# A change to a kernel

A Trainium2 kernel in raw Bass. Each change is traced through the code before it is run; then its result is given, and at the end why.

## The inputs

From the reference program:

~~~python
kernel_name = 'mk_recurrent_d1_jaxref_r4_5c8bf4'
~~~

The reference program's inputs, by name, type and shape:

~~~text
L0_attn_x: float32 [8, 512, 256]
L0_attn_W1q: float32 [256, 256]
L0_attn_b1q: float32 [256]
L0_attn_W2q: float32 [256, 256]
L0_attn_b2q: float32 [256]
L0_attn_W1k: float32 [256, 256]
L0_attn_b1k: float32 [256]
L0_attn_W2k: float32 [256, 256]
L0_attn_b2k: float32 [256]
L0_attn_W1v: float32 [256, 256]
L0_attn_b1v: float32 [256]
L0_attn_W2v: float32 [256, 256]
L0_attn_b2v: float32 [256]
L0_attn_ln_w: float32 [256]
L0_attn_ln_b: float32 [256]
L0_ffn_W1: float32 [1024, 256]
L0_ffn_b1: float32 [1024]
L0_ffn_W2: float32 [256, 1024]
L0_ffn_b2: float32 [256]
~~~

## The kernel

This version passes the check below.

~~~python
import concourse.bass as bass
from concourse import mybir
from contextlib import ExitStack
FP32 = mybir.dt.float32
FP32R = mybir.dt.float32r
ALU = mybir.AluOpType
ACT = mybir.ActivationFunctionType
P = 128
B, T, C = 8, 512, 256
F = 4 * C
TT = T // P
CK = C // P
FT = F // P
EPS = 1e-5
INV_SCALE = 1.0 / float((C * T) ** 0.5)
FULL = (("hi", "hi"), ("lo", "hi"), ("hi", "lo"))
AT_L1, AT_F1, AT_K, AT_V, AT_D, AT_Y0, AT_S, AT_Y1, AT_O = 0, 6, 14, 16, 18, 19, 20, 24, 28
FILLS, BANKS = 32, 8
AT_NONE = (26, 27)
AT_X0 = 2
S_COLS = [T - j * P for j in range(TT)]
S_AT = [sum(S_COLS[:j]) for j in range(TT)]
COL_B1, COL_B2, COL_F1 = 0, 6, 10
ROW_B2V, ROW_F2, ROW_LNW, ROW_LNB = range(4)
WARM_UP = 9
def gated_block(nc, x, x_t, x_norm_rows, w_qkv, w1t, w2t, cols, rows, out):
    ctx = ExitStack()
    with ctx:
        def sb(name, shape, dt=FP32):
            return ctx.enter_context(nc.sbuf_tensor(name, shape, dt))
        def sem(name):
            return ctx.enter_context(nc.semaphore(name))
        ident = sb("ident", [P, P])
        ones = sb("ones", [P, P])
        ones_r = sb("ones_r", [P, P], FP32R)
        causal = sb("causal", [P, P])
        neg_half = sb("neg_half", [P, TT])
        col = sb("col", [P, 18])
        row = sb("row", [P, 4, C])
        w = {"hi": sb("w_hi", [P, 5, CK, C], FP32R), "lo": sb("w_lo", [P, 5, CK, C], FP32R)}
        z_bias = sb("z_bias", [P, CK])
        d_weight = sb("d_weight", [P, CK])
        d_const = sb("d_const", [P, 1])
        w1q = sb("w1q", [P, CK, F], FP32R)
        w2q = sb("w2q", [P, FT, C], FP32R)
        abs_sum = sb("abs_sum", [P, 2])
        thr = sb("thr", [P, 2])
        neg_thr = sb("neg_thr", [P, 2])
        x_all = sb("x_all", [P, B, TT, C])
        xn = sb("xn", [P, TT, C])
        y = sb("y", [P, TT, C])
        gw = sb("gw", [P, TT, C])
        v32 = sb("v32", [P, TT, C])
        v = {"hi": sb("v_hi", [P, TT, C], FP32R), "lo": sb("v_lo", [P, TT, C], FP32R)}
        x_stats = sb("x_stats", [P, TT, 6])
        x_part = sb("x_part", [P, 4, TT])
        x_norm = sb("x_norm", [P, 2, TT])
        x_mean, x_rstd = x_norm[:, 0], x_norm[:, 1]
        x_var = sb("x_var", [P, TT])
        o_stats = sb("o_stats", [P, TT, 6])
        o_part = sb("o_part", [P, 4, TT])
        o_mean = sb("o_mean", [P, TT])
        o_var = sb("o_var", [P, TT])
        o_rstd = sb("o_rstd", [P, TT])
        xT32 = y[:].rearrange("p t c -> p (t c)").rearrange("p (k t) -> p k t", k=CK)
        x_norm_all = xn[:].rearrange("p t c -> p (t c)")
        x_mean_all, x_rstd_all = (x_norm_all.rearrange("q (p n t) -> q n t p", n=2, t=TT)[:, n] for n in range(2))
        xT = {"hi": sb("xT_hi", [P, CK, T], FP32R), "lo": sb("xT_lo", [P, CK, T], FP32R)}
        raw_qkv = sb("raw_qkv", [P, 6, CK, C])
        g = {"hi": sb("g_hi", [P, 6, T], FP32R), "lo": sb("g_lo", [P, 6, T], FP32R)}
        r = {"hi": sb("r_hi", [P, FT, T], FP32R), "lo": sb("r_lo", [P, FT, T], FP32R)}
        z = {"hi": sb("z_hi", [P, CK, T], FP32R), "lo": sb("z_lo", [P, CK, T], FP32R)}
        e32 = sb("e32", [P, T])
        e = {"hi": sb("e_hi", [P, T], FP32R), "lo": sb("e_lo", [P, T], FP32R)}
        d = sb("d", [P, TT])
        s32 = sb("s32", [P, sum(S_COLS)])
        s = {"hi": sb("s_hi", [P, sum(S_COLS)], FP32R), "lo": sb("s_lo", [P, sum(S_COLS)], FP32R)}
        bank = [ctx.enter_context(nc.psum_tensor(f"bank{n}", [P, T], FP32)) for n in range(BANKS)]
        GAMMA = (bank[4][:, 0:1], bank[5][:, 0:1])
        FOLD_Z, FOLD_DW, FOLD_D = bank[7][:, 0:CK], bank[7][:, CK:2 * CK], bank[7][:, 2 * CK:2 * CK + 1]
        RAW1, RAW2 = B - 4, B - 2
        raw1 = x_all[:, RAW1:RAW1 + 2].rearrange("p a t c -> p (a t c)")
        raw2 = x_all[:, RAW2:RAW2 + 2].rearrange("p a t c -> p (a t c)")
        flags = s32[:, 0:F]
        abs_out = r["lo"][:, 0:4].rearrange("p a t -> p (a t)")
        x0_loaded = [sem(f"x0_loaded{h}") for h in range(2)]
        x_loaded, cols_loaded, rows_loaded = sem("x_loaded"), sem("cols_loaded"), sem("rows_loaded")
        qkv_loaded = [sem(f"qkv_loaded{n}") for n in range(6)]
        raw1_loaded, raw2_loaded = sem("raw1_loaded"), sem("raw2_loaded")
        ident_zero, consts_made, causal_filled = sem("ident_zero"), sem("consts_made"), sem("causal_filled")
        ones_rounded = sem("ones_rounded")
        w_hi_made, w_split, w2v_hi_made, w2v_split = (
            sem("w_hi_made"), sem("w_split"), sem("w2v_hi_made"), sem("w2v_split"))
        folded, fold_hi_made, fold_read = sem("folded"), sem("fold_hi_made"), sem("fold_read")
        abs_summed, gamma_summed, thr_made = sem("abs_summed"), sem("gamma_summed"), sem("thr_made")
        flags_made, w1_quantized, w2_quantized = sem("flags_made"), sem("w1_quantized"), sem("w2_quantized")
        x_stats_made, x_var_made, x_rstd_made, xn_made = (
            sem("x_stats_made"), sem("x_var_made"), sem("x_rstd_made"), sem("xn_made"))
        xT_summed, l1_summed, f1_summed, z_summed, d_summed, v_summed, y_summed, s_summed, o_summed = (
            sem(n) for n in ("xT_summed", "l1_summed", "f1_summed", "z_summed", "d_summed", "v_summed", "y_summed",
                             "s_summed", "o_summed"))
        l1_whole, f1_whole = sem("l1_whole"), sem("f1_whole")
        d_read, v_read, y_read, s_read, o_read = (
            sem(n) for n in ("d_read", "v_read", "y_read", "s_read", "o_read"))
        xT_loaded, x_norm_stored, x_norm_loaded = sem("xT_loaded"), sem("x_norm_stored"), sem("x_norm_loaded")
        xT_centred, xT_normalised = sem("xT_centred"), sem("xT_normalised")
        xT_hi_made, xT_split = sem("xT_hi_made"), sem("xT_split")
        g_split, r_split = sem("g_split"), sem("r_split")
        e_half, e_made, e_hi_made, e_split = sem("e_half"), sem("e_made"), sem("e_hi_made"), sem("e_split")
        z_hi_made, z_split = sem("z_hi_made"), sem("z_split")
        v_hi_made, v_split = sem("v_hi_made"), sem("v_split")
        s_hi_made, s_split = sem("s_hi_made"), sem("s_split")
        silu_made, gw_made, last_gw_made, gb_part, gb_made = (
            sem("silu_made"), sem("gw_made"), sem("last_gw_made"), sem("gb_part"), sem("gb_made"))
        o_stats_made, o_var_made, o_rstd_made = sem("o_stats_made"), sem("o_var_made"), sem("o_rstd_made")
        out_made, stored = sem("out_made"), sem("stored")
        STAGES = ((AT_L1, 6, g_split, 6, 0), (AT_F1, FT, r_split, FT, 0), (AT_K, 2, z_split, 2, 0),
                  (AT_V, 2, v_read, 2, 0), (AT_D, 1, d_read, TT, TT - 1), (AT_Y0, 1, y_read, 3, 0),
                  (AT_S, TT, s_read, TT, 0), (AT_Y1, 2, y_read, 3, 1),
                  (AT_O, TT, o_read, TT, 0))
        def reading_of(at):
            if at in AT_NONE:
                at -= BANKS
            for first, fills, read, per_batch, before in STAGES:
                if first <= at < first + fills:
                    return read, per_batch, before + at - first + 1
        block = ctx.enter_context(nc.Block())
        @block.sync
        def _(sp):
            def load_x(b):
                sp.dma_start(x_all[:, b], x[b].rearrange("(t p) c -> p t c", p=P)).then_inc(x_loaded, 16)
            def load_square(n):
                sp.dma_start(raw_qkv[:, n], w_qkv[n].rearrange("(k p) c -> p k c", p=P)).then_inc(qkv_loaded[n], 16)
            sp.dma_start(x_all[:, 0, 0:2], x[0, 0:2 * P].rearrange("(t p) c -> p t c", p=P)).then_inc(x0_loaded[0], 16)
            load_square(3)
            load_square(4)
            load_square(0)
            load_square(1)
            sp.dma_start(raw1.rearrange("p (k f) -> p k f", k=CK),
                         w1t.rearrange("(k p) f -> p k f", p=P)).then_inc(raw1_loaded, 16)
            load_square(2)
            sp.dma_start(raw2.rearrange("p (f c) -> p f c", f=FT),
                         w2t.rearrange("(f p) c -> p f c", p=P)).then_inc(raw2_loaded, 16)
            load_square(5)
            for b in range(1, RAW1):
                if b > 1:
                    sp.wait_ge(x_loaded, 16 * b - 16)
                load_x(b)
            def load_xT(b):
                sp.dma_start(xT32, x_t[b].rearrange("(k p) t -> p k t", p=P)).then_inc(xT_loaded, 16)
            def spread_x_norm(b):
                sp.wait_ge(x_rstd_made, b + 1)
                sp.dma_start(x_norm_rows[b], x_norm[:]).then_inc(x_norm_stored, 16)
                sp.wait_ge(x_norm_stored, 16 * b)
                sp.dma_start(x_norm_all, x_norm_rows[b].rearrange("(o p) n t -> o (p n t)", o=1).broadcast_to((P, 2 * T))
                             ).then_inc(x_norm_loaded, 16)
            load_xT(1)
            sp.wait_ge(xT_summed, CK)
            spread_x_norm(1)
            sp.wait_ge(w1_quantized, 2)
            sp.wait_ge(w2_quantized, 2)
            with sp.Fori(RAW1, B) as b:
                sp.wait_ge(x_loaded, 16 * b - 16)
                load_x(b)
            def store(b, t, tiles, ready):
                sp.wait_ge(out_made, ready)
                sp.dma_start(out[b, t * P:(t + tiles) * P].rearrange("(t p) c -> p t c", p=P),
                             x_all[:, b, t:t + tiles]).then_inc(stored, 16)
            with sp.Fori(1, B - 1) as i:
                sp.wait_ge(gb_made, 2 * i)
                load_xT(i + 1)
                store(i - 1, 0, 2, 2 * i - 1)
                store(i - 1, 2, 2, 2 * i)
                spread_x_norm(i + 1)
            store(B - 2, 0, 2, 2 * B - 3)
            store(B - 2, 2, 2, 2 * B - 2)
            store(B - 1, 0, 2, 2 * B - 1)
            store(B - 1, 2, 1, 2 * B)
            store(B - 1, 3, 1, 2 * B + 1)
            sp.wait_ge(stored, 16 * (2 * B + 1))
        @block.gpsimd
        def _(pool):
            nc.gpsimd.memset(ident[:], 0.0).then_inc(ident_zero, 1)
            nc.gpsimd.memset(neg_half[:], -0.5).then_inc(consts_made, 1)
            pool.wait_ge(ident_zero, 1)
            nc.gpsimd.affine_select(out=ident[:], in_=ident[:], compare_op=ALU.not_equal, fill=1.0, base=0,
                                    pattern=[[-1, P]], channel_multiplier=1).then_inc(consts_made, 1)
            nc.gpsimd.memset(ones[:], 1.0).then_inc(consts_made, 1)
            nc.gpsimd.memset(causal[:], INV_SCALE).then_inc(causal_filled, 1)
            pool.wait_ge(causal_filled, 1)
            nc.gpsimd.affine_select(out=causal[:], in_=causal[:], compare_op=ALU.is_ge, fill=0.0, base=0,
                                    pattern=[[1, P]], channel_multiplier=-1).then_inc(consts_made, 1)
            def x_rstd_of(b):
                pool.wait_ge(x_var_made, b + 1)
                nc.gpsimd.tensor_tensor(x_rstd, x_var[:], neg_half[:], ALU.pow).then_inc(x_rstd_made, 1)
            pool.wait_ge(consts_made, 4)
            x_rstd_of(0)
            pool.wait_ge(qkv_loaded[5], 16)
            nc.gpsimd.tensor_copy(w["hi"][:, 4], raw_qkv[:, 5]).then_inc(w2v_hi_made, 1)
            pool.wait_ge(w2v_hi_made, 1)
            nc.gpsimd.tensor_tensor(w["lo"][:, 4], raw_qkv[:, 5], w["hi"][:, 4].bitcast(FP32),
                                    ALU.subtract).then_inc(w2v_split, 1)
            def xT_normalise(b):
                pool.wait_ge(xT_loaded, 16 * b)
                pool.wait_ge(x_norm_loaded, 16 * b)
                for k in range(CK):
                    half = xT32[:, k].rearrange("q (t p) -> q t p", t=TT)
                    nc.gpsimd.tensor_tensor(half, half, x_mean_all, ALU.subtract).then_inc(xT_centred, 1)
                    pool.wait_ge(xT_centred, CK * (b - 1) + k + 1)
                    nc.gpsimd.tensor_tensor(half, half, x_rstd_all, ALU.mult).then_inc(xT_normalised, 1)
            def batch(i, last=False):
                if not last:
                    x_rstd_of(i + 1)
                    xT_normalise(i + 1)
                pool.wait_ge(v_hi_made, i + 1)
                nc.gpsimd.tensor_tensor(v["lo"][:], v32[:], v["hi"][:].bitcast(FP32),
                                        ALU.subtract).then_inc(v_split, 1)
                def offset(t, tiles, n, gate):
                    part = slice(t, t + tiles)
                    pool.wait_ge(*gate)
                    nc.gpsimd.tensor_tensor(y[:, part], y[:, part], row[:, ROW_LNB:ROW_LNB + 1].broadcast_to((P, tiles, C)),
                                            ALU.mult).then_inc(gb_part, 1)
                    pool.wait_ge(gb_part, 2 * i + n)
                    nc.gpsimd.tensor_tensor(x_all[:, i, part], x_all[:, i, part], y[:, part],
                                            ALU.add).then_inc(gb_made, 1)
                def o_rstd_of(h):
                    half = slice(2 * h, 2 * h + 2)
                    pool.wait_ge(o_var_made, 2 * i + h + 1)
                    nc.gpsimd.tensor_tensor(o_rstd[:, half], o_var[:, half], neg_half[:, half],
                                            ALU.pow).then_inc(o_rstd_made, 1)
                if last:
                    pool.wait_ge(silu_made, 2 * i + 1)
                    nc.gpsimd.tensor_tensor(gw[:, 0:2], y[:, 0:2], row[:, ROW_LNW:ROW_LNW + 1].broadcast_to((P, 2, C)),
                                            ALU.mult).then_inc(last_gw_made, 1)
                    offset(0, 2, 1, (last_gw_made, 1))
                    offset(2, 1, 2, (gw_made, 2 * i + 1))
                    o_rstd_of(0)
                    offset(3, 1, 3, (gw_made, 2 * i + 2))
                else:
                    offset(0, 2, 1, (gw_made, 2 * i + 1))
                    offset(2, 2, 2, (gw_made, 2 * i + 2))
                    o_rstd_of(0)
                o_rstd_of(1)
            pool.wait_ge(rows_loaded, 16)
            batch(0)
            with pool.Fori(1, B - 1) as i:
                batch(i)
            batch(B - 1, last=True)
        @block.scalar
        def _(act):
            act.dma_start(x_all[:, 0, 2:4], x[0, 2 * P:T].rearrange("(t p) c -> p t c", p=P)).then_inc(x0_loaded[1], 16)
            act.dma_start(col[:], cols).then_inc(cols_loaded, 16)
            def weight_hi(n, raw):
                act.wait_ge(qkv_loaded[raw], 16)
                nc.scalar.copy(w["hi"][:, n], raw_qkv[:, raw]).then_inc(w_hi_made, 1)
            def abs_sum_of(n, raw, loaded):
                act.wait_ge(loaded, 16)
                if n:
                    act.wait_ge(abs_summed, n)
                nc.scalar.activation(abs_out, raw, ACT.Abs, accum_out=abs_sum[:, n:n + 1]).then_inc(abs_summed, 1)
            def xT_hi(b):
                act.wait_ge(f1_summed, 8 * b)
                for k in range(CK):
                    act.wait_ge(xT_normalised, CK * (b - 1) + k + 1)
                    nc.scalar.copy(xT["hi"][:, k], xT32[:, k]).then_inc(xT_hi_made, 1)
            weight_hi(0, 0)
            weight_hi(1, 1)
            act.dma_start(row[:], rows.rearrange("(o r) c -> o r c", o=1).broadcast_to((P, 4, C))).then_inc(rows_loaded, 16)
            for k in range(CK):
                act.wait_ge(xT_summed, k + 1)
                nc.scalar.copy(xT["hi"][:, k], bank[AT_X0 + k][:]).then_inc(xT_hi_made, 1)
            act.wait_ge(folded, 1)
            nc.scalar.copy(w["hi"][:, 3].rearrange("p k c -> p (k c)"), bank[6][:]).then_inc(fold_hi_made, 1)
            abs_sum_of(0, raw1, raw1_loaded)
            weight_hi(2, 2)
            act.wait_ge(cols_loaded, 16)
            def batch(i, first=False, last=False):
                for m in range(6):
                    act.wait_ge(l1_summed, 6 * i + m + 1)
                    b1 = col[:, COL_B1 + m:COL_B1 + m + 1]
                    pre = bank[(AT_L1 + m) % BANKS]
                    nc.scalar.activation(g["hi"][:, m], pre[:], ACT.Gelu, bias=b1)
                    nc.scalar.activation(pre[:], pre[:], ACT.Gelu, bias=b1).then_inc(l1_whole, 1)
                    if first and m == 2:
                        abs_sum_of(1, raw2, raw2_loaded)
                for f in range(FT):
                    act.wait_ge(f1_summed, 8 * i + f + 1)
                    if first and f == 0:
                        act.wait_ge(abs_summed, 2)
                    b1 = col[:, COL_F1 + f:COL_F1 + f + 1]
                    pre = bank[(AT_F1 + f) % BANKS]
                    nc.scalar.activation(r["hi"][:, f], pre[:], ACT.Relu, bias=b1)
                    nc.scalar.activation(pre[:], pre[:], ACT.Relu, bias=b1).then_inc(f1_whole, 1)
                if first:
                    act.wait_ge(fold_read, 1)
                for k in range(CK):
                    act.wait_ge(z_summed, 2 * i + k + 1)
                    nc.scalar.activation(z["hi"][:, k], bank[(AT_K + k) % BANKS][:], ACT.Identity,
                                         bias=z_bias[:, k:k + 1]).then_inc(z_hi_made, 1)
                if not last:
                    xT_hi(i + 1)
                act.wait_ge(v_read, 2 * i + 2)
                nc.scalar.copy(v["hi"][:], v32[:]).then_inc(v_hi_made, 1)
                def silu(t, tiles, ready):
                    act.wait_ge(y_read, ready)
                    nc.scalar.activation(y[:, t:t + tiles], y[:, t:t + tiles], ACT.Silu).then_inc(silu_made, 1)
                silu(0, 2, 3 * i + 1)
                for j in range(TT):
                    act.wait_ge(s_read, 4 * i + j + 1)
                    at = slice(S_AT[j], S_AT[j] + S_COLS[j])
                    nc.scalar.copy(s["hi"][:, at], s32[:, at]).then_inc(s_hi_made, 1)
                if not last:
                    silu(2, 2, 3 * i + 3)
                else:
                    silu(2, 1, 3 * i + 2)
                    silu(3, 1, 3 * i + 3)
            batch(0, first=True)
            with act.Fori(1, B - 1) as i:
                batch(i)
            batch(B - 1, last=True)
        @block.vector
        def _(dve):
            STEPS = TT + 5
            HALF_STEPS = 2 + 5
            def aggregate(stats, part, mean, var, steps, ready, made, tiles=slice(0, TT)):
                even_mean, even_sq, odd_mean, odd_sq = (stats[:, tiles, n] for n in (1, 2, 4, 5))
                part, mean, var = part[:, :, tiles], mean[:, tiles], var[:, tiles]
                dve.wait_ge(steps, ready)
                nc.vector.tensor_tensor(part[:, 0], even_mean, odd_mean, ALU.add).then_inc(steps, 1)
                nc.vector.tensor_tensor(part[:, 1], even_mean, odd_mean, ALU.subtract).then_inc(steps, 1)
                nc.vector.scalar_tensor_tensor(part[:, 2], even_sq, C * EPS, odd_sq, ALU.add, ALU.add).then_inc(steps, 1)
                dve.wait_ge(steps, ready + 3)
                nc.vector.tensor_scalar(mean, part[:, 0], 0.5, None, ALU.mult).then_inc(steps, 1)
                nc.vector.scalar_tensor_tensor(part[:, 3], part[:, 1], 0.25, part[:, 1], ALU.mult, ALU.mult).then_inc(steps, 1)
                dve.wait_ge(steps, ready + 5)
                nc.vector.scalar_tensor_tensor(var, part[:, 2], 1.0 / C, part[:, 3], ALU.mult, ALU.add).then_inc(made, 1)
            def x_statistics(b, first=False, second=False):
                if not first:
                    dve.wait_ge(x_loaded, 16 * b)
                    if not second:
                        dve.wait_ge(x_norm_stored, 16 * b - 16)
                for t in range(TT):
                    if first and t % 2 == 0:
                        dve.wait_ge(x0_loaded[t // 2], 16)
                    nc.vector.bn_stats(x_stats[:, t], x_all[:, b, t]).then_inc(x_stats_made, 1)
                aggregate(x_stats, x_part, x_mean, x_var, x_stats_made, STEPS * b + TT, x_var_made)
            def x_normalise0():
                dve.wait_ge(x_rstd_made, 1)
                for t in range(TT):
                    nc.vector.tensor_scalar(xn[:, t], x_all[:, 0, t], x_mean[:, t:t + 1], x_rstd[:, t:t + 1],
                                            ALU.subtract, ALU.mult).then_inc(xn_made, 1)
            def xT_lo(b, src):
                for k in range(CK):
                    dve.wait_ge(xT_hi_made, 2 * b + k + 1)
                    nc.vector.tensor_tensor(xT["lo"][:, k], src[k], xT["hi"][:, k].bitcast(FP32),
                                            ALU.subtract).then_inc(xT_split, 1)
            x_statistics(0, first=True)
            x_normalise0()
            def split_weight(n):
                dve.wait_ge(w_hi_made, n + 1)
                nc.vector.tensor_tensor(w["lo"][:, n], raw_qkv[:, n], w["hi"][:, n].bitcast(FP32),
                                        ALU.subtract).then_inc(w_split, 1)
            split_weight(0)
            split_weight(1)
            xT_lo(0, [bank[AT_X0 + k][:] for k in range(CK)])
            dve.wait_ge(consts_made, 4)
            nc.vector.tensor_copy(ones_r[:], ones[:]).then_inc(ones_rounded, 1)
            def thresholds(n, total):
                dve.wait_ge(gamma_summed, n + 1)
                nc.vector.tensor_scalar(thr[:, n:n + 1], total, 0.5 / (C * F), 0.5 * EPS,
                                        ALU.mult, ALU.add).then_inc(thr_made, 1)
                nc.vector.tensor_scalar(neg_thr[:, n:n + 1], total, -0.5 / (C * F), -0.5 * EPS,
                                        ALU.mult, ALU.add).then_inc(thr_made, 1)
            def quantise(n, raw, quant, done):
                dve.wait_ge(thr_made, 2 * n + 2)
                for h in range(2):
                    part = slice(h * F, (h + 1) * F)
                    if n or h:
                        dve.wait_ge(done if h else w1_quantized, 1 if h else 2)
                    nc.vector.tensor_scalar(flags, raw[:, part], neg_thr[:, n:n + 1], None,
                                            ALU.is_lt).then_inc(flags_made, 1)
                    dve.wait_ge(flags_made, 2 * n + h + 1)
                    nc.vector.scalar_tensor_tensor(quant[:, part], raw[:, part], thr[:, n:n + 1], flags,
                                                   ALU.is_gt, ALU.subtract).then_inc(done, 1)
            dve.wait_ge(fold_hi_made, 1)
            nc.vector.tensor_tensor(w["lo"][:, 3].rearrange("p k c -> p (k c)"), bank[6][:],
                                    w["hi"][:, 3].rearrange("p k c -> p (k c)").bitcast(FP32),
                                    ALU.subtract).then_inc(fold_read, 1)
            split_weight(2)
            thresholds(0, GAMMA[0])
            quantise(0, raw1, w1q[:].rearrange("p a b -> p (a b)"), w1_quantized)
            dve.wait_ge(folded, 2)
            nc.vector.tensor_copy(z_bias[:], FOLD_Z)
            nc.vector.tensor_copy(d_const[:], FOLD_D)
            nc.vector.tensor_copy(d_weight[:], FOLD_DW).then_inc(fold_read, 1)
            dve.wait_ge(rows_loaded, 16)
            dve.wait_ge(cols_loaded, 16)
            def batch(i, first=False, last=False):
                if not (first or last):
                    x_statistics(i + 1)
                def g_lo(m):
                    dve.wait_ge(l1_whole, 6 * i + m + 1)
                    nc.vector.tensor_tensor(g["lo"][:, m], bank[(AT_L1 + m) % BANKS][:], g["hi"][:, m].bitcast(FP32),
                                            ALU.subtract).then_inc(g_split, 1)
                g_lo(0)
                g_lo(1)
                if first:
                    dve.wait_ge(fold_read, 2)
                dve.wait_ge(l1_whole, 6 * i + 3)
                nc.vector.tensor_scalar(e32[:], bank[(AT_L1 + 2) % BANKS][:], d_weight[:, 0:1], None,
                                        ALU.mult).then_inc(e_half, 1)
                g_lo(2)
                dve.wait_ge(l1_whole, 6 * i + 4)
                dve.wait_ge(e_half, i + 1)
                nc.vector.scalar_tensor_tensor(e32[:], bank[(AT_L1 + 3) % BANKS][:], d_weight[:, 1:2], e32[:],
                                               ALU.mult, ALU.add).then_inc(e_made, 1)
                g_lo(3)
                g_lo(4)
                g_lo(5)
                if first:
                    x_statistics(1, second=True)
                dve.wait_ge(e_made, i + 1)
                nc.vector.tensor_copy(e["hi"][:], e32[:]).then_inc(e_hi_made, 1)
                dve.wait_ge(e_hi_made, i + 1)
                nc.vector.tensor_tensor(e["lo"][:], e32[:], e["hi"][:].bitcast(FP32), ALU.subtract).then_inc(e_split, 1)
                if first:
                    thresholds(1, GAMMA[1])
                    quantise(1, raw2, w2q[:].rearrange("p a b -> p (a b)"), w2_quantized)
                for f in range(FT):
                    dve.wait_ge(f1_whole, 8 * i + f + 1)
                    nc.vector.tensor_tensor(r["lo"][:, f], bank[(AT_F1 + f) % BANKS][:], r["hi"][:, f].bitcast(FP32),
                                            ALU.subtract).then_inc(r_split, 1)
                for k in range(CK):
                    dve.wait_ge(z_hi_made, 2 * i + k + 1)
                    nc.vector.scalar_tensor_tensor(z["lo"][:, k], bank[(AT_K + k) % BANKS][:], z_bias[:, k:k + 1],
                                                   z["hi"][:, k].bitcast(FP32), ALU.add, ALU.subtract).then_inc(z_split, 1)
                for n in range(2):
                    dve.wait_ge(v_summed, 2 * i + n + 1)
                    nc.vector.tensor_tensor(v32[:, 2 * n:2 * n + 2],
                                            bank[(AT_V + n) % BANKS][:].rearrange("p (t c) -> p t c", t=2),
                                            row[:, ROW_B2V:ROW_B2V + 1].broadcast_to((P, 2, C)),
                                            ALU.add).then_inc(v_read, 1)
                def y_bias(at, t, tiles, ready):
                    dve.wait_ge(y_summed, ready)
                    nc.vector.tensor_tensor(y[:, t:t + tiles],
                                            bank[at % BANKS][:, 0:tiles * C].rearrange("p (t c) -> p t c", t=tiles),
                                            row[:, ROW_F2:ROW_F2 + 1].broadcast_to((P, tiles, C)),
                                            ALU.add).then_inc(y_read, 1)
                def gate(t, tiles, n):
                    part = slice(t, t + tiles)
                    dve.wait_ge(silu_made, 2 * i + n)
                    nc.vector.tensor_tensor(gw[:, part], y[:, part], row[:, ROW_LNW:ROW_LNW + 1].broadcast_to((P, tiles, C)),
                                            ALU.mult).then_inc(gw_made, 1)
                if not last:
                    xT_lo(i + 1, [xT32[:, k] for k in range(CK)])
                dve.wait_ge(d_summed, i + 1)
                for t in range(TT):
                    at = slice(t * P, (t + 1) * P)
                    nc.vector.scalar_tensor_tensor(e32[:, at], bank[AT_D % BANKS][:, at], d_const[:, 0:1],
                                                   ident[:], ALU.add, ALU.mult, accum_out=d[:, t:t + 1]).then_inc(d_read, 1)
                if not last:
                    dve.wait_ge(xT_split, 2 * i + 4)
                y_bias(AT_Y0, 0, 2, 3 * i + 1)
                dve.wait_ge(d_read, 4 * i + 4)
                def s_scale(j):
                    dve.wait_ge(s_summed, 4 * i + j + 1)
                    src = bank[(AT_S + j) % BANKS]
                    last_op = nc.vector.scalar_tensor_tensor(s32[:, S_AT[j]:S_AT[j] + P], src[:, 0:P], d[:, j:j + 1],
                                                             causal[:], ALU.add, ALU.mult)
                    if S_COLS[j] > P:
                        last_op = nc.vector.tensor_scalar(s32[:, S_AT[j] + P:S_AT[j] + S_COLS[j]], src[:, P:S_COLS[j]],
                                                          d[:, j:j + 1], INV_SCALE, ALU.add, ALU.mult)
                    last_op.then_inc(s_read, 1)
                def s_lo(j):
                    dve.wait_ge(s_hi_made, 4 * i + j + 1)
                    at = slice(S_AT[j], S_AT[j] + S_COLS[j])
                    nc.vector.tensor_tensor(s["lo"][:, at], s32[:, at], s["hi"][:, at].bitcast(FP32),
                                            ALU.subtract).then_inc(s_split, 1)
                s_scale(0)
                for j in range(1, TT):
                    s_scale(j)
                    s_lo(j - 1)
                s_lo(TT - 1)
                if not last:
                    gate(0, 2, 1)
                y_bias(AT_Y1, 2, 1, 3 * i + 2)
                def bn_stats(t):
                    dve.wait_ge(o_summed, 4 * i + t + 1)
                    nc.vector.bn_stats(o_stats[:, t], bank[(AT_O + t) % BANKS][:, 0:C]).then_inc(o_stats_made, 1)
                def centre(tiles):
                    for t in tiles:
                        nc.vector.scalar_tensor_tensor(gw[:, t], bank[(AT_O + t) % BANKS][:, 0:C], o_mean[:, t:t + 1],
                                                       gw[:, t], ALU.subtract, ALU.mult).then_inc(o_read, 1)
                def finish(tiles, rstd, offset):
                    dve.wait_ge(o_rstd_made, 2 * i + rstd)
                    dve.wait_ge(gb_made, 2 * i + offset)
                    dve.wait_ge(o_read, 4 * i + tiles[-1] + 1)
                    for t in tiles:
                        last_op = nc.vector.scalar_tensor_tensor(x_all[:, i, t], gw[:, t], o_rstd[:, t:t + 1],
                                                                 x_all[:, i, t], ALU.mult, ALU.add)
                    last_op.then_inc(out_made, 1)
                def statistics(h):
                    for t in (2 * h, 2 * h + 1):
                        bn_stats(t)
                    aggregate(o_stats, o_part, o_mean, o_var, o_stats_made, HALF_STEPS * (2 * i + h) + 2,
                              o_var_made, slice(2 * h, 2 * h + 2))
                if not last:
                    y_bias(AT_Y1 + 1, 3, 1, 3 * i + 3)
                    gate(2, 2, 2)
                else:
                    gate(2, 1, 2)
                    y_bias(AT_Y1 + 1, 3, 1, 3 * i + 3)
                statistics(0)
                if last:
                    dve.wait_ge(last_gw_made, 1)
                centre((0, 1))
                if not last:
                    statistics(1)
                    centre((2, 3))
                    finish((0, 1), 1, 1)
                    finish((2, 3), 2, 2)
                else:
                    gate(3, 1, 3)
                    finish((0, 1), 1, 1)
                    statistics(1)
                    centre((2, 3))
                    finish((2,), 2, 2)
                    finish((3,), 2, 3)
            batch(0, first=True)
            with dve.Fori(1, B - 1) as i:
                batch(i)
            batch(B - 1, last=True)
        @block.tensor
        def _(pe):
            def claim(i, at, first=False):
                read, per_batch, count = reading_of((at - BANKS) % FILLS)
                if at >= BANKS:
                    pe.wait_ge(read, per_batch * i + count)
                elif not first:
                    pe.wait_ge(read, per_batch * (i - 1) + count)
                return bank[at % BANKS]
            def transpose_x0():
                for t in range(TT):
                    pe.wait_ge(xn_made, t + 1)
                    for k in range(CK):
                        last = nc.tensor.transpose(bank[AT_X0 + k][:, t * P:(t + 1) * P],
                                                   xn[:, t, k * P:(k + 1) * P], ident[:])
                        if t == TT - 1:
                            last.then_inc(xT_summed, 1)
            pe.wait_ge(consts_made, 4)
            for _ in range(WARM_UP):
                nc.tensor.matmul(bank[7][:, 0:P], ones[:], ident[:], start=True, stop=True)
            def split_product(dst, pairs, before_low=None):
                for n, (a, b) in enumerate(pairs):
                    if before_low and n == len(pairs) - CK:
                        pe.wait_ge(*before_low)
                    last = nc.tensor.matmul(dst, a, b, start=(n == 0), stop=(n == len(pairs) - 1))
                return last
            w2qT, w2kT = raw_qkv[:, 3], raw_qkv[:, 4]
            b2q, b2k = col[:, COL_B2:COL_B2 + CK], col[:, COL_B2 + CK:COL_B2 + 2 * CK]
            def fold_weights():
                for n in (3, 4):
                    pe.wait_ge(qkv_loaded[n], 16)
                for n in range(CK):
                    last = split_product(bank[6][:, n * C:(n + 1) * C],
                                         [(w2kT[:, k, n * P:(n + 1) * P], w2qT[:, k]) for k in range(CK)])
                last.then_inc(folded, 1)
            def fold_biases():
                pe.wait_ge(cols_loaded, 16)
                for n in range(CK):
                    split_product(FOLD_DW[:, n:n + 1], [(w2kT[:, k, n * P:(n + 1) * P], b2q[:, k:k + 1])
                                                        for k in range(CK)])
                    split_product(FOLD_Z[:, n:n + 1], [(w2qT[:, k, n * P:(n + 1) * P], b2k[:, k:k + 1])
                                                       for k in range(CK)])
                split_product(FOLD_D, [(b2q[:, k:k + 1].broadcast_to((P, P)), b2k[:, k:k + 1])
                                       for k in range(CK)]).then_inc(folded, 1)
            def sum_partitions(n):
                pe.wait_ge(abs_summed, n + 1)
                nc.tensor.matmul(GAMMA[n], ones[:], abs_sum[:, n:n + 1], start=True, stop=True).then_inc(gamma_summed, 1)
            def ffn_out(i, at, tiles):
                dst = claim(i, at)
                for n, t in enumerate(tiles):
                    last = split_product(dst[:, n * C:(n + 1) * C],
                                         [(r[part][:, f, t * P:(t + 1) * P], w2q[:, f])
                                          for part in ("lo", "hi") for f in range(FT)])
                last.then_inc(y_summed, 1)
            def batch(i, first=False):
                pe.wait_ge(xT_hi_made, 2 * i + 2)
                for m in range(6):
                    if first:
                        pe.wait_ge(w_split, m // 2 + 1)
                    dst = claim(i, AT_L1 + m, first)
                    h = slice((m % 2) * P, (m % 2 + 1) * P)
                    split_product(dst[:], [(w[a][:, m // 2, k, h], xT[b][:, k])
                                           for a, b in FULL for k in range(CK)],
                                  (xT_split, 2 * i + 2) if m == 0 else None).then_inc(l1_summed, 1)
                    if first and m == 1:
                        sum_partitions(0)
                    if first and m == 3:
                        pe.wait_ge(thr_made, 2)
                if first:
                    pe.wait_ge(fold_read, 2)
                    pe.wait_ge(w1_quantized, 2)
                for f in range(FT):
                    if first and f == 4:
                        pe.wait_ge(g_split, 6)
                        sum_partitions(1)
                    if first and f == 7:
                        pe.wait_ge(thr_made, 4)
                    dst = claim(i, AT_F1 + f, first)
                    split_product(dst[:], [(w1q[:, k, f * P:(f + 1) * P], xT[part][:, k])
                                           for part in ("lo", "hi") for k in range(CK)]).then_inc(f1_summed, 1)
                pe.wait_ge(g_split, 6 * i + 4)
                for n in range(CK):
                    dst = claim(i, AT_K + n)
                    h = slice(n * P, (n + 1) * P)
                    split_product(dst[:], [(w[a][:, 3, k, h], g[b][:, 2 + k])
                                           for a, b in FULL for k in range(CK)]).then_inc(z_summed, 1)
                pe.wait_ge(g_split, 6 * i + 6)
                if first:
                    pe.wait_ge(w2v_split, 1)
                for n in range(2):
                    dst = claim(i, AT_V + n)
                    for t in (2 * n, 2 * n + 1):
                        done = split_product(dst[:, (t % 2) * C:(t % 2 + 1) * C],
                                             [(g[a][:, 4 + k, t * P:(t + 1) * P], w[b][:, 4, k])
                                              for a, b in FULL for k in range(CK)])
                    done.then_inc(v_summed, 1)
                if first:
                    pe.wait_ge(ones_rounded, 1)
                pe.wait_ge(e_split, i + 1)
                split_product(claim(i, AT_D)[:], [(ones_r[:], e[part][:]) for part in ("lo", "hi")]).then_inc(d_summed, 1)
                pe.wait_ge(r_split, 8 * i + 8)
                if first:
                    pe.wait_ge(w2_quantized, 2)
                ffn_out(i, AT_Y0, (0, 1))
                pe.wait_ge(z_split, 2 * i + 2)
                for j in range(TT):
                    dst = claim(i, AT_S + j)
                    split_product(dst[:, 0:S_COLS[j]], [(z[a][:, k, j * P:(j + 1) * P], g[b][:, k, j * P:T])
                                                        for a, b in FULL for k in range(CK)]).then_inc(s_summed, 1)
                ffn_out(i, AT_Y1, (2,))
                ffn_out(i, AT_Y1 + 1, (3,))
                pe.wait_ge(v_split, i + 1)
                for t in range(TT):
                    pe.wait_ge(s_split, 4 * i + t + 1)
                    dst = claim(i, AT_O + t)
                    split_product(dst[:, 0:C], [(s[a][:, S_AT[j] + (t - j) * P:S_AT[j] + (t - j + 1) * P], v[b][:, j])
                                                for a, b in FULL for j in range(t + 1)]).then_inc(o_summed, 1)
            fold_weights()
            transpose_x0()
            fold_biases()
            batch(0, first=True)
            with pe.Fori(1, B) as i:
                batch(i)
def kernel(**inputs):
    import numpy as np
    import concourse.bacc as bacc
    from concourse.bass_utils import run_bass_kernel_spmd
    def by_partition(name):
        return np.asarray(inputs[name]).reshape(-1, P).T
    arrays = {"x": np.ascontiguousarray(inputs["L0_attn_x"]),
              "x_t": np.ascontiguousarray(np.swapaxes(inputs["L0_attn_x"], 1, 2))}
    for name in ("W1q", "W1k", "W1v", "W2v"):
        arrays[name] = np.ascontiguousarray(inputs["L0_attn_" + name])
    for name in ("W2q", "W2k"):
        arrays[name] = np.ascontiguousarray(np.asarray(inputs["L0_attn_" + name]).T)
    arrays["w1t"] = np.ascontiguousarray(np.asarray(inputs["L0_ffn_W1"]).T)
    arrays["w2t"] = np.ascontiguousarray(np.asarray(inputs["L0_ffn_W2"]).T)
    arrays["cols"] = np.ascontiguousarray(np.concatenate(
        [by_partition(n) for n in ("L0_attn_b1q", "L0_attn_b1k", "L0_attn_b1v", "L0_attn_b2q", "L0_attn_b2k",
                                   "L0_ffn_b1")], axis=1))
    arrays["rows"] = np.ascontiguousarray(np.stack(
        [np.asarray(inputs[n]) for n in ("L0_attn_b2v", "L0_ffn_b2", "L0_attn_ln_w", "L0_attn_ln_b")]))
    nc = bacc.Bacc("TRN2", target_bir_lowering=False, num_devices=1, dynamic_dma_scratch_size=1024)
    aps = {n: nc.dram_tensor(f"in_{n}", a.shape, FP32, kind="ExternalInput").ap() for n, a in arrays.items()}
    out = nc.dram_tensor("out", (B, T, C), FP32, kind="ExternalOutput").ap()
    x_norm_rows = nc.dram_tensor("x_norm_rows", (B, P, 2, TT), FP32, kind="Internal").ap()
    gated_block(nc, aps["x"], aps["x_t"], x_norm_rows, [aps[n] for n in ("W1q", "W1k", "W1v", "W2q", "W2k", "W2v")],
                aps["w1t"], aps["w2t"], aps["cols"], aps["rows"], out)
    result = run_bass_kernel_spmd(nc, [{f"in_{n}": a for n, a in arrays.items()}], core_ids=[0])
    return result.results[0]["out"]
~~~

## The check

Each version is built for the chip and then run in the instruction-level simulator with its race detector on. The run must end, and the outputs must be finite and agree with the reference within bounds. A version can fail by a data race, a semaphore race, a deadlock, NaN or inf, wrong values, a read of memory that it has not written, or a refusal by the build. The simulator fills memory that was never written with NaN and refuses most reads of bytes that still belong to an earlier tile.

## Change 1, to the kernel above

~~~diff
--- before.py
+++ after.py
@@ -35,6 +35,7 @@
         ones_r = sb("ones_r", [P, P], FP32R)
         causal = sb("causal", [P, P])
         neg_half = sb("neg_half", [P, TT])
+        eps = sb("eps", [P, 1])
         col = sb("col", [P, 18])
         row = sb("row", [P, 4, C])
         w = {"hi": sb("w_hi", [P, 5, CK, C], FP32R), "lo": sb("w_lo", [P, 5, CK, C], FP32R)}
@@ -57,9 +58,9 @@
         x_norm = sb("x_norm", [P, 2, TT])
         x_mean, x_rstd = x_norm[:, 0], x_norm[:, 1]
         x_var = sb("x_var", [P, TT])
-        o_stats = sb("o_stats", [P, TT, 6])
-        o_part = sb("o_part", [P, 4, TT])
-        o_mean = sb("o_mean", [P, TT])
+        v_shift = sb("v_shift", [P, CK + 1])
+        o_square = sb("o_square", [P, TT, C])
+        o_ms = sb("o_ms", [P, TT])
         o_var = sb("o_var", [P, TT])
         o_rstd = sb("o_rstd", [P, TT])
         xT32 = y[:].rearrange("p t c -> p (t c)").rearrange("p (k t) -> p k t", k=CK)
@@ -112,7 +113,8 @@
         s_hi_made, s_split = sem("s_hi_made"), sem("s_split")
         silu_made, gw_made, last_gw_made, gb_part, gb_made = (
             sem("silu_made"), sem("gw_made"), sem("last_gw_made"), sem("gb_part"), sem("gb_made"))
-        o_stats_made, o_var_made, o_rstd_made = sem("o_stats_made"), sem("o_var_made"), sem("o_rstd_made")
+        v_shift_made, v_centred = sem("v_shift_made"), sem("v_centred")
+        o_ms_made, o_var_made, o_rstd_made = sem("o_ms_made"), sem("o_var_made"), sem("o_rstd_made")
         out_made, stored = sem("out_made"), sem("stored")
         STAGES = ((AT_L1, 6, g_split, 6, 0), (AT_F1, FT, r_split, FT, 0), (AT_K, 2, z_split, 2, 0),
                   (AT_V, 2, v_read, 2, 0), (AT_D, 1, d_read, TT, TT - 1), (AT_Y0, 1, y_read, 3, 0),
@@ -176,12 +178,12 @@
             store(B - 2, 2, 2, 2 * B - 2)
             store(B - 1, 0, 2, 2 * B - 1)
             store(B - 1, 2, 1, 2 * B)
-            store(B - 1, 3, 1, 2 * B + 1)
             sp.wait_ge(stored, 16 * (2 * B + 1))
         @block.gpsimd
         def _(pool):
             nc.gpsimd.memset(ident[:], 0.0).then_inc(ident_zero, 1)
             nc.gpsimd.memset(neg_half[:], -0.5).then_inc(consts_made, 1)
+            nc.gpsimd.memset(eps[:], EPS).then_inc(consts_made, 1)
             pool.wait_ge(ident_zero, 1)
             nc.gpsimd.affine_select(out=ident[:], in_=ident[:], compare_op=ALU.not_equal, fill=1.0, base=0,
                                     pattern=[[-1, P]], channel_multiplier=1).then_inc(consts_made, 1)
@@ -193,9 +195,15 @@
             def x_rstd_of(b):
                 pool.wait_ge(x_var_made, b + 1)
                 nc.gpsimd.tensor_tensor(x_rstd, x_var[:], neg_half[:], ALU.pow).then_inc(x_rstd_made, 1)
-            pool.wait_ge(consts_made, 4)
+            pool.wait_ge(consts_made, 5)
             x_rstd_of(0)
-            pool.wait_ge(qkv_loaded[5], 16)
+            pool.wait_ge(v_shift_made, CK + 1)
+            for k in range(CK):
+                nc.gpsimd.tensor_scalar(raw_qkv[:, 5, k], raw_qkv[:, 5, k], v_shift[:, k:k + 1], None,
+                                        ALU.add).then_inc(v_centred, 1)
+            nc.gpsimd.tensor_scalar(row[:, ROW_B2V], row[:, ROW_B2V], v_shift[:, CK:CK + 1], None,
+                                    ALU.add).then_inc(v_centred, 1)
+            pool.wait_ge(v_centred, CK + 1)
             nc.gpsimd.tensor_copy(w["hi"][:, 4], raw_qkv[:, 5]).then_inc(w2v_hi_made, 1)
             pool.wait_ge(w2v_hi_made, 1)
             nc.gpsimd.tensor_tensor(w["lo"][:, 4], raw_qkv[:, 5], w["hi"][:, 4].bitcast(FP32),
@@ -234,8 +242,8 @@
                                             ALU.mult).then_inc(last_gw_made, 1)
                     offset(0, 2, 1, (last_gw_made, 1))
                     offset(2, 1, 2, (gw_made, 2 * i + 1))
+                    offset(3, 1, 3, (gw_made, 2 * i + 2))
                     o_rstd_of(0)
-                    offset(3, 1, 3, (gw_made, 2 * i + 2))
                 else:
                     offset(0, 2, 1, (gw_made, 2 * i + 1))
                     offset(2, 2, 2, (gw_made, 2 * i + 2))
@@ -258,6 +266,12 @@
                 if n:
                     act.wait_ge(abs_summed, n)
                 nc.scalar.activation(abs_out, raw, ACT.Abs, accum_out=abs_sum[:, n:n + 1]).then_inc(abs_summed, 1)
+            def v_shifts():
+                act.wait_ge(qkv_loaded[5], 16)
+                act.wait_ge(rows_loaded, 16)
+                for k, src in enumerate([raw_qkv[:, 5, 0], raw_qkv[:, 5, 1], row[:, ROW_B2V]]):
+                    nc.scalar.activation(o_square[:, k], src, ACT.Identity, scale=-1.0 / C,
+                                         accum_out=v_shift[:, k:k + 1]).then_inc(v_shift_made, 1)
             def xT_hi(b):
                 act.wait_ge(f1_summed, 8 * b)
                 for k in range(CK):
@@ -283,6 +297,7 @@
                     nc.scalar.activation(pre[:], pre[:], ACT.Gelu, bias=b1).then_inc(l1_whole, 1)
                     if first and m == 2:
                         abs_sum_of(1, raw2, raw2_loaded)
+                        v_shifts()
                 for f in range(FT):
                     act.wait_ge(f1_summed, 8 * i + f + 1)
                     if first and f == 0:
@@ -314,14 +329,29 @@
                 else:
                     silu(2, 1, 3 * i + 2)
                     silu(3, 1, 3 * i + 3)
+                if first:
+                    act.wait_ge(v_shift_made, CK + 1)
+                else:
+                    act.wait_ge(o_ms_made, 4 * i)
+                    act.wait_ge(o_rstd_made, 2 * i)
+                for t in range(TT):
+                    act.wait_ge(o_summed, 4 * i + t + 1)
+                    nc.scalar.activation(o_square[:, t], bank[(AT_O + t) % BANKS][:, 0:C], ACT.Square, scale=C ** -0.5,
+                                         accum_out=o_ms[:, t:t + 1]).then_inc(o_ms_made, 1)
+                    if t % 2:
+                        half = slice(t - 1, t + 1)
+                        act.wait_ge(o_ms_made, 4 * i + t + 1)
+                        nc.scalar.activation(o_var[:, half], o_ms[:, half], ACT.Identity,
+                                             bias=eps[:, 0:1]).then_inc(o_var_made, 1)
             batch(0, first=True)
             with act.Fori(1, B - 1) as i:
                 batch(i)
             batch(B - 1, last=True)
+            act.wait_ge(out_made, 2 * B + 1)
+            act.dma_start(out[B - 1, 3 * P:T], x_all[:, B - 1, 3]).then_inc(stored, 16)
         @block.vector
         def _(dve):
             STEPS = TT + 5
-            HALF_STEPS = 2 + 5
             def aggregate(stats, part, mean, var, steps, ready, made, tiles=slice(0, TT)):
                 even_mean, even_sq, odd_mean, odd_sq = (stats[:, tiles, n] for n in (1, 2, 4, 5))
                 part, mean, var = part[:, :, tiles], mean[:, tiles], var[:, tiles]
@@ -363,7 +393,7 @@
             split_weight(0)
             split_weight(1)
             xT_lo(0, [bank[AT_X0 + k][:] for k in range(CK)])
-            dve.wait_ge(consts_made, 4)
+            dve.wait_ge(consts_made, 5)
             nc.vector.tensor_copy(ones_r[:], ones[:]).then_inc(ones_rounded, 1)
             def thresholds(n, total):
                 dve.wait_ge(gamma_summed, n + 1)
@@ -434,6 +464,8 @@
                     dve.wait_ge(z_hi_made, 2 * i + k + 1)
                     nc.vector.scalar_tensor_tensor(z["lo"][:, k], bank[(AT_K + k) % BANKS][:], z_bias[:, k:k + 1],
                                                    z["hi"][:, k].bitcast(FP32), ALU.add, ALU.subtract).then_inc(z_split, 1)
+                if first:
+                    dve.wait_ge(v_centred, CK + 1)
                 for n in range(2):
                     dve.wait_ge(v_summed, 2 * i + n + 1)
                     nc.vector.tensor_tensor(v32[:, 2 * n:2 * n + 2],
@@ -484,13 +516,15 @@
                 if not last:
                     gate(0, 2, 1)
                 y_bias(AT_Y1, 2, 1, 3 * i + 2)
-                def bn_stats(t):
+                def weigh(t):
                     dve.wait_ge(o_summed, 4 * i + t + 1)
-                    nc.vector.bn_stats(o_stats[:, t], bank[(AT_O + t) % BANKS][:, 0:C]).then_inc(o_stats_made, 1)
-                def centre(tiles):
-                    for t in tiles:
-                        nc.vector.scalar_tensor_tensor(gw[:, t], bank[(AT_O + t) % BANKS][:, 0:C], o_mean[:, t:t + 1],
-                                                       gw[:, t], ALU.subtract, ALU.mult).then_inc(o_read, 1)
+                    dve.wait_ge(o_ms_made, 4 * i + t + 1)
+                    if last and t < 2:
+                        dve.wait_ge(last_gw_made, 1)
+                    else:
+                        dve.wait_ge(gw_made, 2 * i + (t - 1 if last else 1 + t // 2))
+                    nc.vector.tensor_tensor(gw[:, t], bank[(AT_O + t) % BANKS][:, 0:C], gw[:, t],
+                                            ALU.mult).then_inc(o_read, 1)
                 def finish(tiles, rstd, offset):
                     dve.wait_ge(o_rstd_made, 2 * i + rstd)
                     dve.wait_ge(gb_made, 2 * i + offset)
@@ -499,31 +533,22 @@
                         last_op = nc.vector.scalar_tensor_tensor(x_all[:, i, t], gw[:, t], o_rstd[:, t:t + 1],
                                                                  x_all[:, i, t], ALU.mult, ALU.add)
                     last_op.then_inc(out_made, 1)
-                def statistics(h):
-                    for t in (2 * h, 2 * h + 1):
-                        bn_stats(t)
-                    aggregate(o_stats, o_part, o_mean, o_var, o_stats_made, HALF_STEPS * (2 * i + h) + 2,
-                              o_var_made, slice(2 * h, 2 * h + 2))
                 if not last:
                     y_bias(AT_Y1 + 1, 3, 1, 3 * i + 3)
                     gate(2, 2, 2)
+                    for t in range(TT):
+                        weigh(t)
+                    finish((0, 1), 1, 1)
+                    finish((2, 3), 2, 2)
                 else:
                     gate(2, 1, 2)
                     y_bias(AT_Y1 + 1, 3, 1, 3 * i + 3)
-                statistics(0)
-                if last:
-                    dve.wait_ge(last_gw_made, 1)
-                centre((0, 1))
-                if not last:
-                    statistics(1)
-                    centre((2, 3))
+                    weigh(0)
+                    gate(3, 1, 3)
+                    weigh(1)
+                    weigh(2)
                     finish((0, 1), 1, 1)
-                    finish((2, 3), 2, 2)
-                else:
-                    gate(3, 1, 3)
-                    finish((0, 1), 1, 1)
-                    statistics(1)
-                    centre((2, 3))
+                    weigh(3)
                     finish((2,), 2, 2)
                     finish((3,), 2, 3)
             batch(0, first=True)
@@ -547,7 +572,7 @@
                                                    xn[:, t, k * P:(k + 1) * P], ident[:])
                         if t == TT - 1:
                             last.then_inc(xT_summed, 1)
-            pe.wait_ge(consts_made, 4)
+            pe.wait_ge(consts_made, 5)
             for _ in range(WARM_UP):
                 nc.tensor.matmul(bank[7][:, 0:P], ones[:], ident[:], start=True, stop=True)
             def split_product(dst, pairs, before_low=None):
~~~

### Trace

1. Diff hunks in order.
- New SBUF `eps` [P,1]. `o_stats`, `o_part`, `o_mean` are replaced by `v_shift` [P,3], `o_square` [P,4,256], `o_ms` [P,4].
- Semaphores: `o_stats_made` goes; `v_shift_made`, `v_centred`, `o_ms_made` come.
- SP loses the store of tile 3 of the last batch; ACT gains it at its end.
- Pool: an extra memset raises `consts_made` to 5; `raw_qkv[:, 5]` and `row[:, ROW_B2V]` are shifted in place; in the last batch `offset(3,...)` moves before `o_rstd_of(0)`.
- ACT: `v_shifts()` after m == 2 of batch 0; a Square/Identity loop at each batch end reads banks 4..7.
- DVE: waits for 5 constants and for `v_centred`; `bn_stats`/`centre`/`statistics` become `weigh`, with a new order in the last batch.
- PE: waits for 5 constants.

2. Space. The large tensors sum to 211968 bytes per partition with `o_square` (4096), and the small ones add 420, giving 212388. Even with 16 KiB of scratch taken from 229376, about 212800 remain; rounding each small tensor up to 32 bytes still gives about 212736. The kernel also sets `dynamic_dma_scratch_size=1024`. It fits. Semaphores number below one hundred.

3. `consts_made`. The increments are neg_half, eps, ident select, ones, causal select: 5. The three waits on it (Pool, DVE, PE) all say 5, so none can be met by a subset. Who orders `eps` before ACT reads it? ACT's `act.wait_ge(o_summed, ...)` follows PE, which passed `pe.wait_ge(consts_made, 5)`.

4. Stores. `stored` receives 12 DMAs in the Fori (i = 1..6, two each), then 4 explicit ones on SP, then one from ACT: 17, and SP waits for 16·17 = 272. As the Trainium skill's DMA page states, only a full count means that all data landed; this wait needs every increment, so no mix of queues can meet it early. ACT waits `out_made` 17: batches 0..6 give 14, the last gives 15, 16, 17. Shapes [128,256] match on both sides.

5. `v_shifts`. Who fills the sources? `qkv_loaded[5]` and `rows_loaded` are awaited on ACT. `scale=-1.0 / C` with `accum_out` gives minus the row mean into `v_shift[:, 0..2]`; each writes its own `o_square[:, k]`. Pool waits `v_shift_made` 3, so ACT's reads of the raw bytes are finished before the in-place add, and `rows_loaded` is covered through ACT. Pool then waits `v_centred` 3 before `tensor_copy(w["hi"][:, 4], ...)`. The operands are all SBUF fp32, with a [P,1] scalar: no PSUM touches Pool.

6. Could the other reader of `row[:, ROW_B2V]` race? DVE reads it in the v32 add, and batch 0 has `dve.wait_ge(v_centred, CK + 1)` just before; later batches follow. The other rows are different bytes. The reader of `w[...][:, 4]`, PE, waits `w2v_split`.

7. Does delaying Pool make a cycle? Pool now stands until ACT passes m == 2 of batch 0. ACT there needs `l1_summed` 3, from PE, which needs `w_split` 1 and 2, xT and `thr_made` only after m == 3. `xn` needs `x_rstd_made` 1, which Pool issues before the new wait. `raw2_loaded` and `qkv_loaded[5]` are issued by SP before any wait. Of Pool's later work, `x_rstd_of(1)` and `w2v_split` are asked for by SP's spread and by PE after F1 and z. No ring.

8. Arithmetic. W2v rows are centred over output columns and b2v likewise, so each v row has zero mean over C; o is a weighted sum of such rows, so its mean is zero up to rounding. Square with `scale=C ** -0.5` and the accumulator gives the mean square; adding `eps` gives var + EPS, what the removed `aggregate` produced. The gate then needs no `o_mean`. v is used nowhere else.

9. ACT loop values. Batch 0: waits `v_shift_made` 3, since `o_square` 0..2 are rewritten; t = 0 waits `o_summed` 1; at t = 1 `o_ms_made` 2 precedes the Identity. Batch 3: waits `o_ms_made` 12 and `o_rstd_made` 6, so Pool has read `o_var`, and the Identity that read `o_ms` has also finished, because Pool waited on its `o_var_made`. Batch 7: 28 and 14. `o_var_made` gains 2 a batch, matching Pool's 2i + h + 1.

10. `o_rstd` overwritten while the previous `finish` reads it? Pool of batch i writes after `o_var_made`, which follows `o_summed` of batch i. PE raised that after `s_split` 4i+1 and more from DVE, later on DVE's queue than `finish` of batch i−1. The skill calls that queue strict FIFO, and the write also follows Pool's waits on `gw_made`, again DVE. The order holds.

11. PSUM. ACT Square and DVE `weigh` read one bank; `dve.wait_ge(o_ms_made, 4 * i + t + 1)` separates them, so the collision that the PSUM page warns of cannot occur. PE reclaims bank 4+t by `o_read`, raised by `weigh` after ACT's read. L1 m = 4 claims fill 28, thus `o_read` 4(i−1)+1. `weigh` has a single PSUM input.

12. Middle batch liveness. DVE does both gates, then `weigh` 0..3, then `finish`. Pool's `offset(2,2,2)` needs `gw_made` 2i+2, already issued. ACT reaches Square after `silu(2,2)`, whose `y_read` 3i+3 DVE gives before `gate(2,2,2)`. PE's O stage needs `s_split` and `v_split`, both upstream. ACT now holds back batch i+1's Gelu until O of batch i, and O never needs that Gelu.

13. Last batch, i = 7. DVE: `gate(2)` gives `gw_made` 15, `y_bias` gives `y_read` 24, `weigh(0)` needs `last_gw_made` 1 and `o_ms_made` 29. ACT passes `silu(3)` on `y_read` 24, then squares. `gate(3)` needs `silu_made` 17 and gives 16. Pool's `offset(3)` waits 16, then `o_rstd_of(0)` runs; `finish((0,1))` comes after `gate(3)`, so the moved lines do not block. `weigh(2)` waits 15 and `weigh(3)` 16, `finish((3,))` waits `gb_made` 17. All of these counts are reached.

14. Could `gw` be weighed before its gate lands? Non-last waits are `gw_made` 2i+1 for t = 0, 1 and 2i+2 for t = 2, 3, matching the two gates; `finish` waits `o_read` 4i+2 and 4i+4. Closed by the semaphore.

15. Weighing. No fault was found. The riskiest new access is ACT's Square on the bank that DVE then multiplies and PE refills; `dve.wait_ge(o_ms_made, 4 * i + t + 1)` closes both. The next is the in-place centring of `row` and `raw_qkv`, closed by `v_centred`. The forecast is that the version runs to its end with matching values.

Verdict before the run: it passes the check (chance of passing: 88 in 100).

### Result

The version passed the check. It also gave the right result on a Trainium2 chip.

## Why change 1 passed

A near version failed with a data race:

~~~text
RaceCondition: Single-core race (core 0)
READ(gw) without proper synchronization with prior op WRITE(gw) which is DVE instruction #90, but this READ is only synchronized with DVE instructions through #89.
Prior Instruction I-782 : DVE TensorTensor wait:S[silu_made]>=2 out=[dt.float32@gw_set+512:[[1024, 128], [1, 512]]] in=[dt.float32@y_set+512:[[1024, 128], [1, 512]], dt.float32@row_set+512:[[1024, 128], [0, 2], [1, 256]]] op=AluOpType.mult  update:S[gw_made]++1
[cut]
~~~

From that version to this one:

~~~diff
--- before.py
+++ after.py
@@ -520,4 +520,8 @@
                     dve.wait_ge(o_summed, 4 * i + t + 1)
                     dve.wait_ge(o_ms_made, 4 * i + t + 1)
+                    if last and t < 2:
+                        dve.wait_ge(last_gw_made, 1)
+                    else:
+                        dve.wait_ge(gw_made, 2 * i + (t - 1 if last else 1 + t // 2))
                     nc.vector.tensor_tensor(gw[:, t], bank[(AT_O + t) % BANKS][:, 0:C], gw[:, t],
                                             ALU.mult).then_inc(o_read, 1)
@@ -540,5 +544,4 @@
                     gate(2, 1, 2)
                     y_bias(AT_Y1 + 1, 3, 1, 3 * i + 3)
-                    dve.wait_ge(last_gw_made, 1)
                     weigh(0)
                     gate(3, 1, 3)
~~~

It could most easily have broken at the in-place `gw[:, t]` multiply in `weigh`. `gate` and `weigh` both run on DVE, and the skill's VectorE page says program order there does not make a read-after-write safe without a semaphore; the message shows the checker asks for the same.

In the near version `weigh` itself waited only on `o_summed` and `o_ms_made`; the `last_gw_made` wait stood before it and served the last batch alone. In batch 0, `gate(2, 2, 2)` is DVE instruction #90, I-782: it waits `silu_made` 2, writes 512 elements of gw from offset 512, and raises `gw_made`. The other counters do not cover it. ACT's Squares follow `silu(2, 2, 3 * i + 3)`, which waits for the `y_bias` just before that gate, likely #89. Hence the cover ends at #89: `gate(0, 2, 1)` is ordered and `gate(2, 2, 2)` is not, so the cut reader is likely `weigh(2)`.

This version adds `dve.wait_ge(gw_made, 2 * i + (t - 1 if last else 1 + t // 2))`: 2 for t = 2 in batch 0. In the last batch t < 2 waits `last_gw_made`, and t = 2, 3 wait 15 and 16. The kernel before the change was protected by the `o_stats_made` waits inside `aggregate`, on DVE increments later than the gates; those went with the removed block.

The trace in hindsight. Step 14 decides it: it asks whether `gw` is weighed before its gate lands, and its counts 2i+1 and 2i+2 recount correctly; step 13's 15 and 16 cover the last batch. Step 15 ranks the PSUM bank first and leaves `gw` out, though the near run broke there.

False: step 2, "about 212736". The 18 small tensors rounded to 32 bytes take 736, so the total is 212704; it still fits below about 212800.

The pass settles space, deadlock and values in steps 2, 7, 8, 12 and 13 for the simulator; the chip run gave the right result too.

To carry over. When a block whose waits also ordered same-engine DVE writes is removed, check each later DVE read of those bytes for a wait on a semaphore raised by the writer or by a later DVE compute instruction, or for an explicit drain; counters from other engines cover only the DVE work that they had waited for, directly or through another engine.
